# A change to a kernel

A Trainium2 kernel in raw Bass. Each change is traced through the code before it is run; then its result is given, and at the end why.

## The inputs

The reference program's inputs, by name, type and shape:

~~~text
x: float32 [4, 512, 128]
ctx_1024: float32 [4, 77, 128]
mask_BxSxS2_ff1: float32 [4, 512, 77]
mask_BxS2_bf0: bool [4, 77]
mask_BxS2_bf1: bool [4, 77]
g_xattn: float32 [4]
g_ffn: float32 [4]
L0_xattn_Wq: float32 [128, 128]
L0_xattn_bq: float32 [128]
L0_xattn_Wk: float32 [128, 128]
L0_xattn_bk: float32 [128]
L0_xattn_Wv: float32 [128, 128]
L0_xattn_bv: float32 [128]
L0_ffn_W_fc: float32 [512, 128]
L0_ffn_ln_w: float32 [512]
L0_ffn_ln_b: float32 [512]
L0_ffn_W_proj: float32 [128, 512]
L1_xattn_Wq: float32 [128, 128]
L1_xattn_bq: float32 [128]
L1_xattn_Wk: float32 [128, 128]
L1_xattn_bk: float32 [128]
L1_xattn_Wv: float32 [128, 128]
L1_xattn_bv: float32 [128]
L1_xattn_Wo: float32 [128, 128]
L1_xattn_bo: float32 [128]
L1_xattn_logit_scale: float32 [16]
L1_xattn_bias_table: float32 [257, 16]
L1_ffn_gate_w: float32 [128, 64]
L1_ffn_gate_b: float32 [64]
L1_ffn_w1: float32 [64, 128, 512]
L1_ffn_b1: float32 [64, 512]
L1_ffn_w2: float32 [64, 512, 128]
L1_ffn_b2: float32 [64, 128]
L2_xattn_ln_x_g: float32 [128]
L2_xattn_ln_x_b: float32 [128]
L2_xattn_ln_l_g: float32 [128]
L2_xattn_ln_l_b: float32 [128]
L2_xattn_qn_g: float32 [64]
L2_xattn_kn_g: float32 [64]
L2_xattn_Wq: float32 [128, 1024]
L2_xattn_Wkv: float32 [128, 2048]
L2_xattn_Wout: float32 [1024, 128]
L2_xattn_bout: float32 [128]
L2_ffn_router_w: float32 [128, 8]
L2_ffn_w1: float32 [8, 128, 352]
L2_ffn_v1: float32 [8, 128, 352]
L2_ffn_w2: float32 [8, 352, 128]
L2_ffn_bias: float32 [128]
L3_xattn_Wq: float32 [128, 128]
L3_xattn_Wk: float32 [128, 128]
L3_xattn_Wv: float32 [128, 128]
L3_xattn_Wo: float32 [128, 128]
L3_xattn_q_norm_w: float32 [8]
L3_xattn_k_norm_w: float32 [8]
L3_ffn_Wg: float32 [16, 128]
L3_ffn_We_gate: float32 [16, 64, 128]
L3_ffn_We_up: float32 [16, 64, 128]
L3_ffn_We_down: float32 [16, 128, 64]
L3_ffn_Ws_gate: float32 [256, 128]
L3_ffn_Ws_up: float32 [256, 128]
L3_ffn_Ws_down: float32 [128, 256]
L3_ffn_Wsg: float32 [1, 128]
~~~

## The kernel

This version passes the check below. Parts that the changes do not touch are left out, as marked.

~~~python
from contextlib import ExitStack, contextmanager
import concourse.bass as bass
import numpy as np
from concourse import mybir
F32 = mybir.dt.float32
BF16 = mybir.dt.bfloat16
I32 = mybir.dt.int32
U32 = mybir.dt.uint32
ALU = mybir.AluOpType
ACT = mybir.ActivationFunctionType
AX = mybir.AxisListType
B, S, D = 4, 512, 128
T = B * S
P = 128
TILES = T // P
QT = S // P
SK = 77
H, DH = 16, 8
QUAD, HQ = 4, 4
ROWS = HQ * SK
CH = 3
# ... lines 22 to 28 left out
class Core:
# ... lines 30 to 32 left out
    def sem(self, name):
        if self.phases:
            self.phases[-1].append(self.nc.alloc_semaphore(name))
            return self.phases[-1][-1]
        return self.ctx.enter_context(self.nc.semaphore(name))
# ... lines 38 to 45 left out
def load_shared(c):
# ... lines 47 to 62 left out
    loaded, got, x_in = c.sem("shared_loaded"), c.sem("shared_cast"), c.sem("x_loaded")
# ... lines 64 to 89 left out
def layer_norm(c, name, pieces, loads=None, scratch=None, eps=LN_EPS):
# ... lines 91 to 93 left out
    with ExitStack() as ctx, c.phase():
        cen = ctx.enter_context(nc.psum_tensor(name + "_cen", [P, 4, 512], F32))
        var = ctx.enter_context(nc.psum_tensor(name + "_var", [P, 4, 512], F32))
        if scratch is None:
            scratch = ctx.enter_context(nc.sbuf_tensor(name + "_scratch", [P, 6, 512], F32))
        sq, lnv, rstd = scratch[:, 0:2, :], scratch[:, 2:4, :], scratch[:, 4:6, :]
        centred, squared, var_ready, logged, rstd_ready, normed, shifted = (
            c.sem(f"{name}_{s}") for s in ("centred", "squared", "var_ready", "logged", "rstd_ready", "normed", "shifted"))
        with nc.Block() as block:
# ... lines 103 to 122 left out
            def _(act):
                def scale(i):
# ... lines 125 to 128 left out
                    nc.scalar.activation(lnv[:, i % 2, :w], var[:, i % 4, :w], ACT.Ln, bias=addend,
                                         scale=factor).then_inc(logged, 1)
                    act.wait_ge(logged, i + 1)
                    nc.scalar.activation(rstd[:, i % 2, :w], lnv[:, i % 2, :w], ACT.Exp,
                                         scale=-0.5).then_inc(rstd_ready, 1)
                nc.scalar.preload_act_table_set(LOG_EXP)
                for i, (_, _, w, _, _) in enumerate(pieces):
# ... lines 136 to 138 left out
                    nc.scalar.activation(sq[:, i % 2, :w], cen[:, i % 4, :w], ACT.Square).then_inc(squared, 1)
# ... lines 140 to 164 left out
def ternary_ffn(c, name, gate):
# ... lines 166 to 168 left out
    with ExitStack() as ctx, c.phase():
        def sb(n, shape, dt=F32):
            return ctx.enter_context(nc.sbuf_tensor(f"{name}_{n}", shape, dt))
        def ps(n, shape):
            return ctx.enter_context(nc.psum_tensor(f"{name}_{n}", shape, F32))
        def sem(n):
            return c.sem(f"{name}_{n}")
# ... lines 176 to 182 left out
        loaded, rounded, totals, summed, folded = (sem(n) for n in ("loaded", "rounded", "totals", "summed", "folded"))
# ... lines 184 to 236 left out
        (x_updated, h_ready, gelued, squared, acc_ready, mu_sq, var_made, var_log, rstd_ready, y_scaled, up_ready) = (
            sem(n) for n in ("x_updated", "h_ready", "gelued", "squared", "acc_ready", "mu_sq", "var_made", "var_log",
# ... lines 239 to 241 left out
        with nc.Block() as block:
# ... lines 243 to 264 left out
            def _(act):
                with act.Fori(0, B) as b:
# ... lines 267 to 272 left out
                    nc.scalar.activation(mu2[:, :], MU[:, :], ACT.Square, scale=1.0 / NJ).then_inc(mu_sq, 1)
                    act.wait_ge(var_made, b + 1)
                    nc.scalar.activation(lnv[:, :], v[:, :], ACT.Ln, bias=LN_EPS).then_inc(var_log, 1)
                    act.wait_ge(var_log, b + 1)
                    nc.scalar.activation(rstd[:, :], lnv[:, :], ACT.Exp, scale=-0.5).then_inc(rstd_ready, 1)
                    act.wait_ge(y_scaled, b + 1)
                    nc.scalar.activation(up[:, :], yn[:, :], ACT.Identity, bias=st[:, 8:9],
                                         scale=c.gates[:, gate:gate + 1]).then_inc(up_ready, 1)
# ... lines 281 to 295 left out
class Router:
    def __init__(self, c, ctx, name, E, weight, bias=None):
# ... lines 298 to 300 left out
        self.loaded = c.sem(name + "_loaded")
# ... lines 302 to 305 left out
def route(c, ctx, router, softmax=True):
# ... lines 307 to 309 left out
    with ExitStack() as own:
# ... lines 311 to 315 left out
        logits, made, exped, found = (c.sem(f"{name}_{n}") for n in ("logits", "made", "exped", "found"))
# ... lines 317 to 320 left out
        with nc.Block() as block:
# ... lines 322 to 329 left out
            def _(act):
                if softmax:
                    nc.scalar.preload_act_table_set(LOG_EXP)
                    act.wait_ge(made, 2)
                    nc.scalar.activation(e[:, :, :], s[:, :, :], ACT.Exp).then_inc(exped, 1)
# ... lines 335 to 362 left out
def expert_weights(c, ctx, name, E, top, place, normalise):
    nc = c.nc
    wt = ctx.enter_context(nc.sbuf_tensor(name + "_wt", [P, TILES, P], F32))
    with ExitStack() as own:
        hot = own.enter_context(nc.sbuf_tensor(name + "_hot", [P, 2, TILES, E], F32))
        r = own.enter_context(nc.sbuf_tensor(name + "_nr", [P, 2, TILES], F32))
        ready = c.sem(name + "_weights")
# ... lines 370 to 393 left out
def dense_glu_moe(c, name, gate):
# ... lines 395 to 398 left out
    with ExitStack() as ctx, c.phase():
# ... lines 400 to 402 left out
        def ps(n, shape):
            return ctx.enter_context(nc.psum_tensor(f"{name}_{n}", shape, F32))
        def sem(n):
            return c.sem(f"{name}_{n}")
# ... lines 407 to 413 left out
        (loaded, bias_made, x_updated, up_ready, hv_ready, gelued, multiplied, down_done, y_ready, w_ready, y_added,
         turned) = (sem(n) for n in ("loaded", "bias_made", "x_updated", "up_ready", "hv_ready", "gelued",
# ... lines 416 to 430 left out
        with nc.Block() as block:
# ... lines 432 to 464 left out
            def _(act):
                nc.scalar.preload_act_table_set(GELU)
                act.wait_ge(bias_made, 1)
                with act.Fori(0, B) as b:
# ... lines 469 to 473 left out
                    nc.scalar.activation(up[:, :], TR[:, :], ACT.Identity, bias=bias[:, 1:2],
                                         scale=c.gates[:, gate:gate + 1]).then_inc(up_ready, 1)
# ... lines 476 to 511 left out
def shared_moe(c, name, gate):
# ... lines 513 to 516 left out
    with ExitStack() as ctx, c.phase():
# ... lines 518 to 520 left out
        def ps(n, shape):
            return ctx.enter_context(nc.psum_tensor(f"{name}_{n}", shape, F32))
        def sem(n):
            return c.sem(f"{name}_{n}")
# ... lines 525 to 530 left out
        loaded, turned, wt_copied, sg_ready, sg_made = (
            sem(n) for n in ("loaded", "turned", "wt_copied", "sg_ready", "sg_made"))
# ... lines 533 to 540 left out
        GP, UP, BP = (ps(n, [P, 2, S]) for n in ("GP", "UP", "BP"))
        YP = ps("YP", [P, S])
# ... lines 543 to 568 left out
        x_updated, gu_ready, silued, up_mult, gated, y_ready = (
            sem(n) for n in ("x_updated", "gu_ready", "silued", "up_mult", "gated", "y_ready"))
# ... lines 571 to 618 left out
class ExpertRing:
    SLOTS, EARLY = 16, 8
    PAIRS = 32
    def __init__(self, c, ctx):
        R = self.SLOTS
        self.slots = [self.buffers(c, ctx, i) for i in range(self.EARLY)]
        self.loaded = [c.sem(f"ring_loaded{i}") for i in range(R)]
# ... lines 626 to 635 left out
def first_expert_loads(c, ring):
    c.disp = c.nc.dram_tensor("dispatched", [4096 + 3 * T, D], F32, kind="Internal").ap()
    c.rows_zeroed = c.sem("rows_zeroed")
# ... lines 639 to 644 left out
def capacity_moe(c, name, gate, ring):
    nc, d = c.nc, c.dram
    E, TOPK, CAP = 64, 3, 64
    PAIRS, R = ring.PAIRS, ring.SLOTS
# ... lines 649 to 651 left out
    with ExitStack() as whole, ExitStack() as ctx, c.phase():
# ... lines 653 to 658 left out
        b_loaded = c.sem(name + "_b_loaded")
# ... lines 660 to 669 left out
        def sem(n):
            return c.sem(f"{name}_{n}")
        slot_in = sb("slot_in", [P, TOPK * TILES], U32)
        scattered = sem("scattered")
        with ExitStack() as own:
# ... lines 675 to 685 left out
            loaded, hots, counted, exped, turned, tok_ready, slots = (
                sem(n) for n in ("loaded", "hots", "counted", "exped", "turned", "tok_ready", "slots"))
            hots_done = []
            with nc.Block() as block:
# ... lines 690 to 756 left out
                def _(act):
# ... lines 758 to 763 left out
                    nc.scalar.activation(gk[:, :, :], ge[:, :, :], ACT.Exp).then_inc(exped, 1)
# ... lines 765 to 783 left out
        (rows_in, rows_turned, buf_ready, h_ready, b_added, gelued, y_ready, y_kept, stored) = (
            sem(n) for n in ("rows_in", "rows_turned", "buf_ready", "h_ready", "b_added", "gelued", "y_ready",
                             "y_kept", "stored"))
        rows = [sem(f"rows{i}") for i in range(4)]
# ... lines 788 to 902 left out
        with ExitStack() as own:
# ... lines 904 to 906 left out
            gathered = [sem(f"gathered{g}") for g in range(G)]
            summed, back, x_updated = sem("summed"), sem("back"), sem("x_updated")
# ... lines 909 to 950 left out
def latent_attention(c, name, gate):
    nc, d = c.nc, c.dram
    NP, HD, NK = 8, 64, 5
    R = B * NP
    with ExitStack() as ctx, c.phase():
        def sb(n, shape, dt=F32):
            return ctx.enter_context(nc.sbuf_tensor(f"{name}_{n}", shape, dt))
        def ps(n, shape):
            return ctx.enter_context(nc.psum_tensor(f"{name}_{n}", shape, F32))
        def sem(n):
            return c.sem(f"{name}_{n}")
# ... lines 962 to 966 left out
        blk = sb("blk", [P, P])
        ones64 = sb("ones64", [P, HD])
        keym = sb("keym", [P, B * SK], I32)
        negQ = sb("negQ", [P, B, SK], BF16)
        rowm = sb("rowm", [P, B], I32)
# ... lines 972 to 977 left out
        sq, clip, lnn, rn = (sb(n, [P, 2, S]) for n in ("sq", "clip", "lnn", "rn"))
# ... lines 979 to 981 left out
        negm = sb("negm", [P, 2, S], BF16)
        prob = sb("prob", [P, 2 * NK, S])
        acc = sb("acc", [P, 2, S])
        lnd, rden = sb("lnd", [P, S]), sb("rden", [P, S])
# ... lines 986 to 992 stand in the diff
            for dst, src in loads:
                sp.dma_start(dst, d[src]).then_inc(loaded, 16)
            sp.dma_start(keym[:, :], d["keymask2"].partition_broadcast(P)).then_inc(loaded, 16)
        twice = (1.0 + LN_EPS, LN_EPS * LN_EPS)
        layer_norm(c, name + "_n",
                   [(c.ctxrep[:, :, 0:SK], cn[:, :], B * SK, (1.0, LN_EPS), (vec[:, 0:1], vec[:, 1:2], (vec_in, 16)))]
# ... lines 999 to 1010 stand in the diff
         den_made, den_log, den_ready, o_normed, y_ready, x_updated) = (sem(n) for n in (
            "v_ready", "v_copied", "s_ready", "s_used", "nm_made", "nm_turned", "negm_ready", "t_ready", "p_ready",
            "added", "summed", "pv_done", "den_made", "den_log", "den_ready", "o_normed", "y_ready", "x_updated"))
        FIRST_V = QT + 2 * B
        def half(h):
            return slice(HD * h, HD * h + HD)
        def width(k):
            return SK if k == 0 else P
        def keys_of(r, k):
            b, p = divmod(r, NP)
            if k == 0:
                return lambda h: knc[half(h), p, b * SK:(b + 1) * SK]
            return lambda h: kn[half(h), r % 4, (k - 1) * P:k * P]
        def values_of(r, k):
            b, p = divmod(r, NP)
            g = r // 4
            if k == 0:
                return lambda h: Vc[0:SK, b, p * P + HD * h:p * P + HD * h + HD]
            at = (p % 4) * P
            return lambda h: V[:, g % 2, k - 1, at + HD * h:at + HD * h + HD]
# ... lines 1031 to 1036 left out
        with nc.Block() as block:
            @block.tensor
            def _(pe):
                def project(g):
                    b, p = divmod(g, NP)
                    nc.tensor.matmul(QP[:, :], Wq[:, p * P:(p + 1) * P], c.xn[:, b * S:(b + 1) * S],
                                     start=True, stop=True).then_inc(q_ready, 1)
                    if g:
# ... lines 1045 to 1057 stand in the diff
                    for j in range(2):
                        p = 2 * i + j
                        mm = nc.tensor.matmul(TP[:, j, 0:B * SK], Wk[:, p * P:(p + 1) * P], cn[:, :],
                                              start=True, stop=True)
                    mm.then_inc(c_ready, 1)
                def mean_context(i):
                    pe.wait_ge(c_squared, i + 1)
                    for j in range(2):
                        mm = nc.tensor.matmul(SP[:, j, 0:B * SK], blk[:, :], prob[:, j, 0:B * SK],
                                              start=True, stop=True)
                    mm.then_inc(cs_ready, 1)
                def maxima(g, u):
                    if u == 0:
                        pe.wait_ge(q_cast, g + 1)
                        pe.wait_ge(k_cast, g + 1)
# ... lines 1073 to 1075 left out
                    if u < QT:
                        for h in range(2):
                            mm = nc.tensor.matmul(SP[:, h, :], qnb[half(h), g % 4, u * P:(u + 1) * P],
                                                  knb[half(h), g % 4, :], start=True, stop=True)
                    else:
                        for h in range(2):
                            nc.tensor.matmul(SP[:, h, 0:QT * SK].rearrange("q (t k) -> q t k", t=QT),
                                             c.onesb[half(h), :],
                                             negQ[half(h), b:b + 1, :].broadcast_to([HD, QT, SK]),
                                             start=True, stop=False, skip_group_check=True)
                        for t in range(QT):
                            for h in range(2):
                                mm = nc.tensor.matmul(SP[:, h, t * SK:(t + 1) * SK],
                                                      qnb[half(h), g % 4, t * P:(t + 1) * P],
                                                      kncb[half(h), p, b * SK:(b + 1) * SK],
# ... lines 1091 to 1097 left out
                def scores(r, k):
                    n, keys = width(k), keys_of(r, k)
                    for h in range(2):
                        if r or k:
                            pe.wait_ge(p_ready, (r * NK + k - 1) * 2 + h + 1)
                        nc.tensor.matmul(TP[0:n, h, :], keys(h), qn[half(h), r % 4, :], start=True, stop=False)
                    if k == 0:
                        pe.wait_ge(negm_ready, r + 1)
                    for h in range(2):
                        nc.tensor.matmul(TP[0:n, h, :], c.onesb[half(h), 0:n], negm[half(h), r % 2, :],
                                         start=False, stop=True).then_inc(t_ready, 1)
                def values(r, k):
                    n, of = width(k), values_of(r, k)
                    if k == 0:
                        if r:
                            pe.wait_ge(o_normed, r)
                        pe.wait_ge(v_copied, v_count(r - r % 4 - 1) if r >= 4 else FIRST_V)
                    pe.wait_ge(p_ready, (r * NK + k) * 2 + 2)
                    for h in range(2):
                        mm = nc.tensor.matmul(O[half(h), :], of(h), prob[0:n, 2 * k + h, :],
                                              start=k == 0, stop=k == NK - 1)
# ... lines 1119 to 1126 stand in the diff
                def make_values(r):
                    g, j = group(r), r % 4
                    b = g // 2
                    pe.wait_ge(q_normed, min(r + 4, R))
                    nc.tensor.matmul(QP[:, :], c.xn[:, b * S + j * P:b * S + (j + 1) * P],
                                     Wv[:, (g % 2) * S:(g % 2 + 1) * S], start=True, stop=True).then_inc(v_ready, 1)
                def output(b, bank, pairs):
                    for p in pairs:
                        pe.wait_ge(o_normed, b * NP + (p + 1 if bank is KP else NP))
                        mm = nc.tensor.matmul(bank[:, :], Wo[:, p, :], on[:, p, :], start=p == 0, stop=p == NP - 1)
# ... lines 1137 to 1155 stand in the diff
                pe.wait_ge(c_clipped, 3)
                mean_context(3)
                pe.wait_ge(q_normed, 3)
                pe.wait_ge(k_normed, 3)
                for i in range(FIRST_V):
                    if i >= 2:
                        pe.wait_ge(v_copied, i - 1)
                    bank = (QP, KP)[i % 2]
                    if i < QT:
                        mm = nc.tensor.matmul(bank[:, :], c.xn[:, i * P:(i + 1) * P], Wv[:, 0:S], start=True, stop=True)
                    else:
                        b, j = divmod(i - QT, 2)
                        mm = nc.tensor.matmul(bank[0:SK, :], cn[:, b * SK:(b + 1) * SK], Wv[:, j * S:(j + 1) * S],
                                              start=True, stop=True)
                    mm.then_inc(v_ready, 1)
                pe.wait_ge(c_clipped, 4)
                pe.wait_ge(c_cast, 4)
# ... lines 1173 to 1179 stand in the diff
                    b, p = divmod(r, NP)
                    for s in range(NK):
                        scores(r, s)
                        if s < NK - 1 and r + 1 < R:
                            maxima(r + 1, s + 1)
# ... lines 1185 to 1189 left out
                            sums(r - 1)
                        if s == 1 and r + 3 < R:
                            pe.wait_ge(v_copied, v_count(r - 1) if has_values(r - 1) else FIRST_V)
                            project(r + 3)
                        if s == 2:
# ... lines 1195 to 1220 stand in the diff
                pe.wait_ge(k_normed, R)
                output(B - 1, KP, range(NP))
            @block.scalar
            def _(act):
                def square_q(g):
                    act.wait_ge(q_ready, g + 1)
# ... lines 1227 to 1247 stand in the diff
                        act.wait_ge(cs_ready, i)
                    nc.scalar.activation(prob[:, 0:2, 0:B * SK], TP[:, :, 0:B * SK], ACT.Square).then_inc(c_squared, 1)
                def rms_context(i):
                    act.wait_ge(c_clipped, i + 1)
                    nc.scalar.activation(prob[:, 4:6, 0:B * SK], prob[:, 2:4, 0:B * SK], ACT.Ln).then_inc(c_log, 1)
# ... lines 1253 to 1255 left out
                    nc.scalar.activation(prob[:, 6:8, 0:B * SK], prob[:, 4:6, 0:B * SK], ACT.Exp,
                                         scale=-0.5).then_inc(c_rms, 1)
                def exponentials(r, k):
                    n, b = width(k), r // NP
                    for h in range(2):
# ... lines 1261 to 1267 left out
                        elif k < 4:
                            act.wait_ge(c_normed, 4)
                        nc.scalar.activation(prob[0:n, 2 * k + h, :], TP[0:n, h, :], ACT.Exp,
                                             bias=rowneg[0:n, b:b + 1] if k == 0 else 0.0).then_inc(p_ready, 1)
                def copy_values(r):
                    g, j = group(r), r % 4
                    act.wait_ge(v_ready, FIRST_V + r + 1)
                    nc.scalar.copy(V[:, g % 2, j, :], QP[:, :]).then_inc(v_copied, 1)
                def denominators(r):
                    act.wait_ge(den_made, r + 1)
                    nc.scalar.activation(lnd[:, :], DEN[:, :], ACT.Ln).then_inc(den_log, 1)
                    act.wait_ge(den_log, r + 1)
                    if r:
                        act.wait_ge(o_normed, r)
                    nc.scalar.activation(rden[:, :], lnd[:, :], ACT.Exp, scale=-1.0).then_inc(den_ready, 1)
                act.wait_ge(prep, 6)
                nc.scalar.preload_act_table_set(LOG_EXP)
                for g in range(3):
# ... lines 1286 to 1293 stand in the diff
                for r in range(R):
                    for k in range(NK):
                        exponentials(r, k)
# ... lines 1297 to 1333 stand in the diff
                    dve.wait_ge(cs_ready, i + 1)
                    if i:
                        dve.wait_ge(c_log, i)
                    nc.vector.tensor_scalar(prob[:, 2:4, 0:B * SK], SP[:, :, 0:B * SK], 1.0 / HD, 1e-16,
# ... lines 1338 to 1343 left out
                def copy_first_values(i):
                    dve.wait_ge(v_ready, i + 1)
                    bank = (QP, KP)[i % 2]
                    if i < QT:
                        ins = nc.vector.tensor_copy(V[:, 0, i, :], bank[:, :])
                    else:
                        b, j = divmod(i - QT, 2)
                        ins = nc.vector.tensor_copy(Vc[0:SK, b, j * S:(j + 1) * S], bank[0:SK, :])
                    ins.then_inc(v_copied, 1)
                def reduce(g, u):
                    dve.wait_ge(s_ready, g * NK + u + 1)
                    if u < QT:
                        nc.vector.tensor_reduce(lat[:, g % 2, 2 * u:2 * u + 2], SP[:, :, :], AX.X, ALU.max,
                                                negate=True).then_inc(s_used, 1)
                    else:
                        nc.vector.tensor_reduce(con[:, g % 2, :].rearrange("q (t h) -> q h t", h=2),
                                                SP[:, :, 0:QT * SK].rearrange("q h (t k) -> q h t k", t=QT), AX.X,
                                                ALU.max, negate=True).then_inc(s_used, 1)
                def combine(g):
# ... lines 1363 to 1365 left out
                    nc.vector.tensor_tensor(nm[:, :, 0:P:HD], lat[:, g % 2, :].rearrange("q (t h) -> q t h", h=2),
                                            con[:, g % 2, :].rearrange("q (t h) -> q t h", h=2), ALU.min).then_inc(nm_made, 1)
                def shift(g):
                    dve.wait_ge(nm_turned, g + 1)
                    nc.vector.tensor_copy(negm[:, g % 2, :], turned).then_inc(negm_ready, 1)
# ... lines 1371 to 1376 left out
                def normalise(r):
# ... lines 1378 to 1380 left out
                    nc.vector.tensor_tensor(on[:, r % NP, :], O[:, :], rden[:, :], ALU.mult).then_inc(o_normed, 1)
                def update(b, bank):
                    dve.wait_ge(y_ready, b + 1)
                    nc.vector.scalar_tensor_tensor(out=c.xT[:, b * S:(b + 1) * S], in0=bank[:, :],
# ... lines 1385 to 1387 left out
                nc.vector.tensor_scalar(cv[:, 0:1], vec[:, 4:5], HD ** -0.5, None, ALU.mult).then_inc(prep, 1)
                nc.vector.tensor_tensor(cv[:, 1:2], vec[:, 6:7], c.gates[:, gate:gate + 1], ALU.mult).then_inc(prep, 1)
                nc.vector.memset(nm[:, :, :], 0.0).then_inc(prep, 1)
                nc.vector.memset(ones64[:, :], 1.0).then_inc(prep, 1)
                nc.vector.tensor_scalar(negQ[:, :, :], keym[:, :].rearrange("p (b k) -> p b k", b=B), -NEG / HD,
                                        NEG / HD, ALU.mult, ALU.add).then_inc(prep, 1)
                nc.vector.tensor_scalar(rowneg[0:SK, :], rowm[0:SK, :], -NEG, NEG, ALU.mult, ALU.add).then_inc(prep, 1)
# ... lines 1395 to 1402 stand in the diff
                    norm_context(g)
                clip_context(3)
                norm_context(3)
                for i in range(FIRST_V):
                    copy_first_values(i)
                for u in range(NK):
                    reduce(0, u)
                combine(0)
                reduce(1, 0)
                shift(0)
# ... lines 1413 to 1432 stand in the diff
                        reduce(r + 1, 4)
                        combine(r + 1)
                    if r + 3 < R:
# ... lines 1436 to 1441 stand in the diff
                normalise(R - 1)
                update(B - 1, KP)
                dve.wait_ge(x_updated, B)
            @block.gpsimd
            def _(pool):
                def cast_q(g):
                    pool.wait_ge(q_normed, g + 1)
                    nc.gpsimd.tensor_copy(qnb[:, g % 4, :], qn[:, g % 4, :]).then_inc(q_cast, 1)
                def cast_k(g):
                    pool.wait_ge(k_normed, g + 1)
                    nc.gpsimd.tensor_copy(knb[:, g % 4, :], kn[:, g % 4, :]).then_inc(k_cast, 1)
# ... lines 1453 to 1470 left out
                                                ALU.add).then_inc(added, 1)
                for g in range(3):
                    cast_q(g)
                    cast_k(g)
# ... lines 1475 to 1485 stand in the diff
    nc, d = c.nc, c.dram
    with ExitStack() as ctx, c.phase():
        def sb(n, shape, dt=F32):
            return ctx.enter_context(nc.sbuf_tensor(f"{name}_{n}", shape, dt))
        def ps(n, shape):
            return ctx.enter_context(nc.psum_tensor(f"{name}_{n}", shape, F32))
        def sem(n):
            return c.sem(f"{name}_{n}")
# ... lines 1494 to 1515 left out
        if relbias:
# ... lines 1517 to 1522 left out
            rowm = sb("rowm", [P, B * CH], I32)
# ... lines 1524 to 1530 left out
        loaded, tall_in, bq_loaded, bq_cast = sem("loaded"), sem("tall_in"), sem("bq_loaded"), sem("bq_cast")
# ... lines 1532 to 1536 left out
        if relbias:
            loads += [(keym[:, :], d["keymask"].partition_broadcast(P)), (rowm[0:CR, :], d["rowkeymask"])]
# ... lines 1539 to 1553 left out
        TP, A = ps("TP", [P, QUAD, 512]), ps("A", [P, 2, 512])
        O, DEN = ps("O", [P, 512]), ps("DEN", [P, 512])
        turned = A[:, 0, 0:S // 2].bitcast(BF16)
        (k_ready, k_sq, k_ms, k_log, k_made, q_ready, q_sq, q_ms, q_log, q_rms, q_parts, q_added, q_made, q_cast,
         v_ready, v_made, consts, exp_scale, kb_made, masked, k_step, k_spread, tall_made) = (sem(n) for n in (
            "k_ready", "k_sq", "k_ms", "k_log", "k_made", "q_ready", "q_sq", "q_ms", "q_log", "q_rms", "q_parts",
            "q_added", "q_made", "q_cast", "v_ready", "v_made", "consts", "exp_scale", "kb_made", "masked", "k_step",
            "k_spread", "tall_made"))
        (s_ready, s_used, nm_turned, negm_ready, t_ready, t_added, p_ready, pv_done, den_log, den_ready, o_copied,
         o_normed, y_ready, up_ready, x_updated) = (sem(n) for n in (
            "s_ready", "s_used", "nm_turned", "negm_ready", "t_ready", "t_added", "p_ready", "pv_done", "den_log",
            "den_ready", "o_copied", "o_normed", "y_ready", "up_ready", "x_updated"))
# ... lines 1566 to 1571 left out
        with nc.Block() as block:
# ... lines 1573 to 1577 left out
            def _(pe):
                def maxima(b, u):
                    t, half = u // 2, u % 2
                    if u == 0:
                        pe.wait_ge(q_cast, b + 1)
# ... lines 1583 to 1585 left out
                    if u == 0 and b:
                        pe.wait_ge(negm_ready, b)
                    for j in range(2):
                        g = 2 * half + j
# ... lines 1590 to 1597 left out
                    for j in range(2):
                        g = 2 * half + j
# ... lines 1600 to 1612 left out
                def scores(n):
# ... lines 1614 to 1620 left out
                    if i == 0:
                        pe.wait_ge(negm_ready, b + 1)
# ... lines 1623 to 1625 left out
                def values(n):
# ... lines 1627 to 1632 left out
                    for g in range(QUAD):
                        nc.tensor.matmul(O[quarter(g), :], vexp[0:r, b, i * P + 32 * g:i * P + 32 * g + 32],
                                         prob[0:r, 4 * (n % 2) + g, :], start=i == 0, stop=i == CH - 1)
                    for g in range(QUAD):
                        mm = nc.tensor.matmul(DEN[quarter(g), :], c.rowmask[0:r, i, :],
                                              prob[0:r, 4 * (n % 2) + g, :], start=i == 0, stop=i == CH - 1)
                    mm.then_inc(pv_done, 1)
                def output(b):
                    pe.wait_ge(den_log, b + 1)
                    pe.wait_ge(o_normed, b + 1)
                    nc.tensor.matmul(DEN[:, :], Wo[:, :], on[:, :], start=True, stop=True).then_inc(y_ready, 1)
                pe.wait_ge(loaded, nload)
                ctxall = c.ctxrep[:, :, 0:SK]
                nc.tensor.matmul(DEN[:, 0:KV], Wk[:, :], ctxall, start=True, stop=True).then_inc(k_ready, 1)
                if rope:
                    nc.tensor.matmul(O[:, 0:KV], Wkp[:, :], ctxall, start=True, stop=True).then_inc(k_ready, 1)
                def queries(b):
                    tokens = c.xn[:, b * S:(b + 1) * S]
                    if not rope:
                        if b >= 2:
                            pe.wait_ge(q_made, b - 1)
                        nc.tensor.matmul(A[:, b % 2, :], Wq[:, :], tokens, start=True, stop=True).then_inc(q_ready, 1)
# ... lines 1655 to 1658 left out
                    nc.tensor.matmul(pair[:, 0, :], Wq[:, :], tokens, start=True, stop=True).then_inc(q_ready, 1)
                    nc.tensor.matmul(pair[:, 1, :], Wqp[:, :], tokens, start=True, stop=True).then_inc(q_ready, 1)
                def squares(b):
# ... lines 1662 to 1664 left out
                    if b >= 2:
                        pe.wait_ge(q_log, b - 1)
                    nc.tensor.matmul((DEN, O)[b % 2][:, :], blk8[:, :], rsq[:, b % 2, :], start=True,
# ... lines 1668 to 1721 left out
            def _(act):
                def exponential(n, j):
# ... lines 1724 to 1731 left out
                    nc.scalar.activation(prob[0:r, at:at + 2, :], (added if adds else TP)[0:r, 2 * j:2 * j + 2, :],
                                         ACT.Exp, bias=rowkeep[0:r, b, CH + i:CH + i + 1] if relbias else 0.0)\
                        .then_inc(p_ready, 1)
                def denominators(b):
                    act.wait_ge(pv_done, CH * b + CH)
                    nc.scalar.activation(lnd[:, :], DEN[:, :], ACT.Ln).then_inc(den_log, 1)
                    act.wait_ge(den_log, b + 1)
                    if b:
                        act.wait_ge(o_normed, b)
                    nc.scalar.activation(rden[:, :], lnd[:, :], ACT.Exp, scale=-1.0).then_inc(den_ready, 1)
                    if b < B - 1:
                        nc.scalar.copy(osb[:, :], O[:, :]).then_inc(o_copied, 1)
                def raise_by(b):
                    act.wait_ge(y_ready if wo else o_normed, b + 1)
                    if b:
                        act.wait_ge(x_updated, b)
                    nc.scalar.activation(up[:, :], DEN[:, :] if wo else on[:, :], ACT.Identity, bias=cv[:, 2:3],
                                         scale=c.gates[:, gate:gate + 1]).then_inc(up_ready, 1)
                nc.scalar.preload_act_table_set(LOG_EXP)
                act.wait_ge(loaded, nload)
                if relbias:
                    nc.scalar.activation(cv[:, 3:4], vec[:, 4:5], ACT.Exp).then_inc(exp_scale, 1)
                if rope:
                    def square(b):
                        act.wait_ge(q_ready, 2 * b + 1)
                        if b >= 2:
                            act.wait_ge(q_ms, b - 1)
                        nc.scalar.activation(rsq[:, b % 2, :], (TP if b % 2 else A)[:, 0, :],
                                             ACT.Square).then_inc(q_sq, 1)
                    def rms(b):
                        act.wait_ge(q_ms, b + 1)
                        nc.scalar.activation(rln[:, b % 2, :], (DEN, O)[b % 2][:, :], ACT.Ln,
                                             bias=DH * 1e-6).then_inc(q_log, 1)
                        act.wait_ge(q_log, b + 1)
                        if b >= 2:
                            act.wait_ge(q_made, b - 1)
                        nc.scalar.activation(rr[:, b % 2, :], rln[:, b % 2, :], ACT.Exp, scale=-0.5).then_inc(q_rms, 1)
                    act.wait_ge(k_ready, 1)
                    nc.scalar.activation(prob[:, 0, 0:KV], DEN[:, 0:KV], ACT.Square).then_inc(k_sq, 1)
                    square(0)
                    act.wait_ge(k_ms, 1)
                    nc.scalar.activation(prob[:, 1, 0:KV], TP[:, 3, 0:KV], ACT.Ln, bias=1e-6,
                                         scale=1.0 / DH).then_inc(k_log, 1)
                    act.wait_ge(k_log, 1)
                    nc.scalar.activation(prob[:, 2, 0:KV], prob[:, 1, 0:KV], ACT.Exp, scale=-0.5).then_inc(k_log, 1)
                    for b in range(1, B):
                        square(b)
                        rms(b - 1)
                    rms(B - 1)
                else:
                    act.wait_ge(k_ready, 1)
                    nc.scalar.activation(kT[:, :], DEN[:, 0:KV], ACT.Identity, bias=vec[:, 1:2]).then_inc(k_made, 1)
                    act.wait_ge(consts, 3)
                    for b in range(B):
                        act.wait_ge(q_ready, b + 1)
                        nc.scalar.activation(qT[:, b * S:(b + 1) * S], A[:, b % 2, :], ACT.Identity, bias=cv[:, 1:2],
                                             scale=cv[:, 0:1]).then_inc(q_made, 1)
# ... lines 1789 to 1791 left out
                for n in range(N):
                    b, i = divmod(n, CH)
                    exponential(n, 0)
                    if i == 0 and b:
                        denominators(b - 1)
# ... lines 1797 to 1799 left out
                denominators(B - 1)
                raise_by(B - 1)
            @block.vector
            def _(dve):
                def reduce(b, u):
                    t, half = u // 2, u % 2
                    dve.wait_ge(s_ready, b * NU + u + 1)
                    if b and u == 0:
                        dve.wait_ge(nm_turned, b)
                    nc.vector.tensor_reduce(
                        nm[:, t, 64 * half:64 * half + 64].rearrange("p (a x) -> p a x", a=2)[:, :, 0:HQ],
                        A[:, :, 0:ROWS].rearrange("p a (h k) -> p a h k", h=HQ),
                        AX.X, ALU.max, negate=True).then_inc(s_used, 1)
                def shift(b):
                    dve.wait_ge(nm_turned, b + 1)
                    nc.vector.tensor_copy(negm[:, b % 2, :], turned).then_inc(negm_ready, 1)
# ... lines 1816 to 1852 left out
                if relbias:
                    rows = rowm[0:CR, :].rearrange("p (b i) -> p b i", b=B)
# ... lines 1855 to 1864 left out
                elif rope:
                    dve.wait_ge(k_ready, 2)
                    dve.wait_ge(k_sq, 1)
                    nc.vector.scalar_tensor_tensor(out=prob[:, 3, 0:KV], in0=DEN[:, 0:KV], scalar=vec[:, 4:5],
                                                   in1=kcs[:, 0, :], op0=ALU.mult, op1=ALU.mult).then_inc(k_made, 1)
                    nc.vector.scalar_tensor_tensor(out=prob[:, 4, 0:KV], in0=O[:, 0:KV], scalar=vec[:, 5:6],
# ... lines 1871 to 1875 left out
                    dve.wait_ge(k_log, 2)
# ... lines 1877 to 1887 left out
                def rotate(b):
                    pair, i = TP if b % 2 else A, b % 2
                    dve.wait_ge(q_ready, 2 * b + 2)
# ... lines 1891 to 1897 left out
                    dve.wait_ge(q_rms, b + 1)
                    nc.vector.tensor_tensor(qT[:, b * S:(b + 1) * S], ra[:, i, :], rr[:, i, :],
                                            ALU.mult).then_inc(q_made, 1)
                def cast(b):
                    dve.wait_ge(q_made, b + 1)
                    nc.vector.tensor_copy(qb[:, b * S:(b + 1) * S], qT[:, b * S:(b + 1) * S]).then_inc(q_cast, 1)
# ... lines 1904 to 1920 left out
                reduce(0, 0)
                reduce(0, 1)
                for b in range(B):
                    spread_values(b)
                    if b < 3:
                        reduce(0, 2 * b + 2)
                        reduce(0, 2 * b + 3)
# ... lines 1928 to 1930 left out
                for n in range(N):
# ... lines 1932 to 1936 left out
                    if units:
                        reduce(b + 1, units[0])
# ... lines 1939 to 1945 left out
                nc.vector.tensor_tensor(on[:, :], O[:, :], rden[:, :], ALU.mult).then_inc(o_normed, 1)
# ... lines 1947 to 1950 left out
            def _(pool):
# ... lines 1952 to 1961 left out
                for b in range(B - 1):
                    pool.wait_ge(den_ready, b + 1)
                    pool.wait_ge(o_copied, b + 1)
                    nc.gpsimd.tensor_tensor(on[:, :], osb[:, :], rden[:, :], ALU.mult).then_inc(o_normed, 1)
# ... lines 1966 to 1968 left out
def flamingo_kernel(nc, dram, out):
    with ExitStack() as ctx:
# ... lines 1971 to 1984 left out
        stored = c.sem("stored")
# ... lines 1986 to 1990 left out
def shape_constants():
# ... lines 1992 to 2005 left out
    def rope(n, theta):
        freqs = f(theta) ** (-np.arange(0, DH, 2, dtype=f) / f(DH))
        ang = np.arange(n, dtype=f)[:, None] * freqs[None]
        half = d % DH % (DH // 2)
# ... lines 2010 to 2021 left out
def layout(i):
# ... lines 2023 to 2035 left out
    half = DH // 2
# ... lines 2037 to 2117 left out
~~~

## The check

Each version is built for the chip and then run in the instruction-level simulator with its race detector on. The run must end, and the outputs must be finite and agree with the reference within bounds. A version can fail by a data race, a semaphore race, a deadlock, NaN or inf, wrong values, a read of memory that it has not written, or a refusal by the build. The simulator fills memory that was never written with NaN and refuses most reads of bytes that still belong to an earlier tile.

## Change 1, to the kernel above

~~~diff
--- before.py
+++ after.py
@@ -986,7 +986,7 @@
         on = sb("on", [P, NP, S])
         loaded, vec_in, prep = sem("loaded"), sem("vec_in"), sem("prep")
         loads = [(Wq[:, :], "A2_Wq"), (Wk[:, :], "A2_Wk"), (Wv[:, :], "A2_Wv"), (Wo[:, :, :], "A2_Wo"),
-                 (blk[:, :], "blk64"), (rowm[0:SK, :], "rowmask2")]
+                 (rowm[0:SK, :], "rowmask2")]
         nload = 16 * (len(loads) + 1)
         def start_loads(sp):
             sp.dma_start(vec[:, :], d["A2_vec"]).then_inc(vec_in, 16)
@@ -999,12 +999,14 @@
                    + [(c.xT[:, s:s + S], c.xn[:, s:s + S], S, twice, (vec[:, 2:3], vec[:, 3:4], None))
                       for s in range(0, T, S)], start_loads, prob)
         TP, SP = ps("TP", [P, 2, S]), ps("SP", [P, 2, S])
-        O, DEN, QP, KP = (ps(n, [P, S]) for n in ("O", "DEN", "QP", "KP"))
+        MS = ps("MS", [P, 2, S])
+        DEN, O = MS[:, 0, :], MS[:, 1, :]
+        QP, KP = (ps(n, [P, S]) for n in ("QP", "KP"))
         turned = DEN[:, 0:S // 2].bitcast(BF16)
-        (q_ready, k_ready, q_squared, k_squared, qs_ready, ks_ready, q_clipped, k_clipped, q_log, k_log, q_rms, k_rms,
-         q_normed, k_normed, q_cast, k_cast) = (sem(n) for n in (
-            "q_ready", "k_ready", "q_squared", "k_squared", "qs_ready", "ks_ready", "q_clipped", "k_clipped", "q_log",
-            "k_log", "q_rms", "k_rms", "q_normed", "k_normed", "q_cast", "k_cast"))
+        (q_ready, k_ready, q_squared, k_squared, ms_ready, ms_clipped, ms_log, ms_rms, q_normed, k_normed, q_cast,
+         k_cast) = (sem(n) for n in (
+            "q_ready", "k_ready", "q_squared", "k_squared", "ms_ready", "ms_clipped", "ms_log", "ms_rms", "q_normed",
+            "k_normed", "q_cast", "k_cast"))
         (c_ready, c_squared, cs_ready, c_clipped, c_log, c_rms, c_normed, c_cast) = (sem(n) for n in (
             "c_ready", "c_squared", "cs_ready", "c_clipped", "c_log", "c_rms", "c_normed", "c_cast"))
         (v_ready, v_copied, s_ready, s_used, nm_made, nm_turned, negm_ready, t_ready, p_ready, added, summed, pv_done,
@@ -1045,13 +1047,15 @@
                         pe.wait_ge(k_normed, g)
                     nc.tensor.matmul(KP[:, :], Wk[:, p * P:(p + 1) * P], c.xn[:, b * S:(b + 1) * S],
                                      start=True, stop=True).then_inc(k_ready, 1)
-                def mean_q(g):
+                def means(g):
                     pe.wait_ge(q_squared, g + 1)
-                    nc.tensor.matmul(DEN[:, :], blk[:, :], sq[:, 0, :], start=True, stop=True).then_inc(qs_ready, 1)
-                def mean_k(g, bank=None):
-                    pe.wait_ge(k_squared, g + 1)
-                    nc.tensor.matmul((DEN if bank is None else bank)[:, :], blk[:, :], sq[:, 1, :], start=True,
-                                     stop=True).then_inc(ks_ready, 1)
+                    pe.wait_ge(k_squared, 2 * g + 2)
+                    for h in range(2):
+                        nc.tensor.matmul(MS[half(h), 0, :], ones64[half(h), :], sq[half(h), 0, :], start=True,
+                                         stop=True)
+                        mm = nc.tensor.matmul(MS[half(1 - h), 1, :], ones64[half(h), :], sq[half(h), 1, :],
+                                              start=True, stop=True)
+                    mm.then_inc(ms_ready, 1)
                 def project_context(i):
                     if i:
                         pe.wait_ge(c_normed, i)
@@ -1119,8 +1123,8 @@
                     mm.then_inc(pv_done, 1)
                 def sums(r):
                     pe.wait_ge(summed, 2 * r + 2)
-                    if r + 3 < R:
-                        pe.wait_ge(k_clipped, r + 4)
+                    if r + 1 < R:
+                        pe.wait_ge(negm_ready, r + 2)
                     for h in range(2):
                         mm = nc.tensor.matmul(DEN[half(h), :], ones64[:, :], acc[:, h, :], start=True, stop=True)
                     mm.then_inc(den_made, 1)
@@ -1137,19 +1141,17 @@
                     if p == NP - 1:
                         mm.then_inc(y_ready, 1)
                 pe.wait_ge(loaded, nload)
+                pe.wait_ge(prep, 6)
                 project(0)
                 project_context(0)
-                mean_q(0)
-                mean_k(0, O)
+                means(0)
                 mean_context(0)
                 for g in (1, 2):
                     pe.wait_ge(q_normed, g)
                     project(g)
                     project_context(g)
-                    pe.wait_ge(q_clipped, g)
-                    mean_q(g)
-                    pe.wait_ge(k_clipped, g)
-                    mean_k(g, O)
+                    pe.wait_ge(ms_clipped, g)
+                    means(g)
                     pe.wait_ge(c_clipped, g)
                     mean_context(g)
                 project_context(3)
@@ -1173,7 +1175,7 @@
                 for u in range(NK):
                     maxima(0, u)
                 maxima(1, 0)
-                pe.wait_ge(q_clipped, 3)
+                pe.wait_ge(ms_clipped, 3)
                 turn(0)
                 pe.wait_ge(c_normed, 4)
                 for r in range(R):
@@ -1195,26 +1197,26 @@
                             if r + 3 < R:
                                 if r:
                                     pe.wait_ge(den_log, r)
-                                mean_q(r + 3)
+                                    pe.wait_ge(o_normed, r)
+                                means(r + 3)
                             if p == 0 and b:
+                                if r + 3 < R:
+                                    pe.wait_ge(ms_clipped, r + 4)
                                 output(b - 1, O, range(NP))
                         if s == 3:
                             if p == 0 and b:
                                 pe.wait_ge(x_updated, b)
+                            elif r + 3 < R:
+                                pe.wait_ge(ms_clipped, r + 4)
                             for k in range(3):
                                 values(r, k)
                         if s == 4:
                             if r + 1 < R:
-                                if r + 3 < R:
-                                    pe.wait_ge(q_clipped, r + 4)
-                                else:
+                                if r + 3 >= R:
                                     pe.wait_ge(den_log, r)
                                 turn(r + 1)
                             if has_values(r):
                                 make_values(r)
-                            if r + 3 < R:
-                                pe.wait_ge(negm_ready, r + 2)
-                                mean_k(r + 3)
                 values(R - 1, 3)
                 values(R - 1, 4)
                 sums(R - 1)
@@ -1227,21 +1229,16 @@
                     nc.scalar.activation(sq[:, 0, :], QP[:, :], ACT.Square).then_inc(q_squared, 1)
                 def square_k(g):
                     act.wait_ge(k_ready, g + 1)
-                    nc.scalar.activation(sq[:, 1, :], KP[:, :], ACT.Square).then_inc(k_squared, 1)
-                def rms_q(g):
-                    act.wait_ge(q_clipped, g + 1)
-                    nc.scalar.activation(lnn[:, 0, :], clip[:, 0, :], ACT.Ln).then_inc(q_log, 1)
-                    act.wait_ge(q_log, g + 1)
+                    for h in range(2):
+                        nc.scalar.activation(sq[half(1 - h), 1, :], KP[half(h), :], ACT.Square).then_inc(k_squared, 1)
+                def rms(g):
+                    act.wait_ge(ms_clipped, g + 1)
+                    nc.scalar.activation(lnn[:, :, :], clip[:, :, :], ACT.Ln).then_inc(ms_log, 1)
+                    act.wait_ge(ms_log, g + 1)
                     if g:
                         act.wait_ge(q_normed, g)
-                    nc.scalar.activation(rn[:, 0, :], lnn[:, 0, :], ACT.Exp, scale=-0.5).then_inc(q_rms, 1)
-                def rms_k(g):
-                    act.wait_ge(k_clipped, g + 1)
-                    nc.scalar.activation(lnn[:, 1, :], clip[:, 1, :], ACT.Ln).then_inc(k_log, 1)
-                    act.wait_ge(k_log, g + 1)
-                    if g:
                         act.wait_ge(k_normed, g)
-                    nc.scalar.activation(rn[:, 1, :], lnn[:, 1, :], ACT.Exp, scale=-0.5).then_inc(k_rms, 1)
+                    nc.scalar.activation(rn[:, :, :], lnn[:, :, :], ACT.Exp, scale=-0.5).then_inc(ms_rms, 1)
                 def square_context(i):
                     act.wait_ge(c_ready, i + 1)
                     if i:
@@ -1286,8 +1283,7 @@
                     square_q(g)
                     square_k(g)
                     square_context(g)
-                    rms_q(g)
-                    rms_k(g)
+                    rms(g)
                     rms_context(g)
                 square_context(3)
                 rms_context(3)
@@ -1297,37 +1293,27 @@
                         if k == 0 and r:
                             if has_values(r - 1):
                                 copy_values(r - 1)
-                            if r + 2 < R:
-                                rms_k(r + 2)
-                        if k == 1:
-                            if r:
-                                denominators(r - 1)
-                            if r + 3 < R:
-                                square_q(r + 3)
+                            denominators(r - 1)
+                        if k == 1 and r + 3 < R:
+                            square_q(r + 3)
+                            square_k(r + 3)
                         if k == 3 and r + 3 < R:
-                            rms_q(r + 3)
-                            square_k(r + 3)
+                            rms(r + 3)
                 denominators(R - 1)
             @block.vector
             def _(dve):
-                def clip_q(g):
-                    dve.wait_ge(qs_ready, g + 1)
+                def clip_means(g):
+                    dve.wait_ge(ms_ready, g + 1)
                     if g:
-                        dve.wait_ge(q_log, g)
-                    nc.vector.tensor_scalar(clip[:, 0, :], DEN[:, :], 1.0 / HD, 1e-16, ALU.mult,
-                                            ALU.max).then_inc(q_clipped, 1)
-                def clip_k(g, bank=None):
-                    dve.wait_ge(ks_ready, g + 1)
-                    if g:
-                        dve.wait_ge(k_log, g)
-                    nc.vector.tensor_scalar(clip[:, 1, :], (DEN if bank is None else bank)[:, :], 1.0 / HD, 1e-16,
-                                            ALU.mult, ALU.max).then_inc(k_clipped, 1)
+                        dve.wait_ge(ms_log, g)
+                    nc.vector.tensor_scalar(clip[:, :, :], MS[:, :, :], 1.0 / HD, 1e-16, ALU.mult,
+                                            ALU.max).then_inc(ms_clipped, 1)
                 def norm_q(g):
-                    dve.wait_ge(q_rms, g + 1)
+                    dve.wait_ge(ms_rms, g + 1)
                     nc.vector.scalar_tensor_tensor(out=qn[:, g % 4, :], in0=QP[:, :], scalar=cv[:, 0:1],
                                                    in1=rn[:, 0, :], op0=ALU.mult, op1=ALU.mult).then_inc(q_normed, 1)
                 def norm_k(g):
-                    dve.wait_ge(k_rms, g + 1)
+                    dve.wait_ge(ms_rms, g + 1)
                     nc.vector.scalar_tensor_tensor(out=kn[:, g % 4, :], in0=KP[:, :], scalar=vec[:, 5:6],
                                                    in1=rn[:, 1, :], op0=ALU.mult, op1=ALU.mult).then_inc(k_normed, 1)
                 def clip_context(i):
@@ -1395,8 +1381,7 @@
                 dve.wait_ge(prep, 6)
                 nc.vector.tensor_scalar(c.xT[:, :], c.xT[:, :], cv[:, 1:2], None, ALU.add).then_inc(prep, 1)
                 for g in range(3):
-                    clip_q(g)
-                    clip_k(g, O)
+                    clip_means(g)
                     clip_context(g)
                     norm_q(g)
                     norm_k(g)
@@ -1413,20 +1398,15 @@
                 dve.wait_ge(prep, 7)
                 for r in range(R):
                     b, p = divmod(r, NP)
-                    if r and r + 2 < R:
-                        clip_k(r + 2)
                     if r + 1 < R:
                         reduce(r + 1, 1)
-                    if r and r + 2 < R:
-                        norm_k(r + 2)
-                    if r + 1 < R:
-                        reduce(r + 1, 2)
                     if r:
                         normalise(r - 1)
                     if r + 1 < R:
+                        reduce(r + 1, 2)
                         reduce(r + 1, 3)
                     if r + 3 < R:
-                        clip_q(r + 3)
+                        clip_means(r + 3)
                     if p == 0 and b:
                         update(b - 1, O)
                     if r + 1 < R:
@@ -1436,6 +1416,8 @@
                         norm_q(r + 3)
                     if r + 1 < R:
                         shift(r + 1)
+                    if r + 3 < R:
+                        norm_k(r + 3)
                     if r + 2 < R:
                         reduce(r + 2, 0)
                     add_last(r)
@@ -1475,11 +1457,10 @@
                     cast_context(g)
                 cast_context(3)
                 for r in range(R):
-                    if r and r + 2 < R:
-                        cast_k(r + 2)
                     add_chunks(r)
                     if r + 3 < R:
                         cast_q(r + 3)
+                        cast_k(r + 3)
                 pool.wait_ge(added, 6 * R)
 def quad_attention(c, name, gate, wq, wk, wv, bq=None, bk=None, bv=None, wo=None, bo=None,
                    mask=False, relbias=False, rope=False, more_loads=None):
~~~

### Trace

1. Diff in order.
   - `loads` loses `(blk[:, :], "blk64")`, and `nload` follows `len(loads)`.
   - PSUM: `MS` [P,2,S] replaces O and DEN, with DEN = plane 0 and O = plane 1. The q/k semaphores merge into `ms_ready`, `ms_clipped`, `ms_log`, `ms_rms`.
   - PE: `means(g)` replaces `mean_q`/`mean_k`, using ones64 on half rows. `sums` waits on `negm_ready`. The prologue waits `prep` 6. The main loop moves waits around.
   - ACT: `square_k` becomes two half writes with swapped partitions. `rms` handles both planes.
   - DVE: `clip_means` handles both planes. `normalise` and `norm_k` move.
   - Pool: `cast_k(r+3)` follows `cast_q(r+3)`.

2. PSUM space. TP 2 banks, SP 2, MS 2, QP 1, KP 1 make 8 banks of 2 KiB. This fills the 16 KiB per partition exactly, the same total as before.

3. The removed load: does any reader of `blk` remain? The allocation `blk = sb("blk", [P, P])` stays. `mean_q` and `mean_k`, which read it, are gone. But `mean_context` is unchanged: `nc.tensor.matmul(SP[:, j, 0:B * SK], blk[:, :], prob[:, j, 0:B * SK]`. It is called as `mean_context(0)`, in the loop for g = 1 and 2, and as `mean_context(3)`. So four calls read all 128 x 128 words of `blk`.

4. Who writes `blk` now? The printed writer was the DMA from `d["blk64"]` in `start_loads`, which walks `loads`. After the change, `loads` holds Wq, Wk, Wv, Wo and rowm. `start_loads` adds vec and keym. The DVE prep lines write cv, nm, ones64, negQ and rowneg. No added line writes `blk`. With 5 entries `nload` becomes 16 * 6 = 96, and 5 + keym deliver 96, so `pe.wait_ge(loaded, nload)` passes and nothing holds the read back. Some lines are left out, but all of them are unchanged, and the only printed fill of this local tensor was the deleted one.

5. When is the read met? PE order is project(0), project_context(0), means(0), mean_context(0). `means(0)` needs q_squared 1 and k_squared 2; square_q(0) and both halves of square_k(0) supply them. `mean_context(0)` waits c_squared 1, from square_context(0), next on ACT. It is reached in the prologue on every schedule.

6. Are the means values right? In square_k, KP[0:64] is squared into sq[64:128,1] and KP[64:128] into sq[0:64,1]. In means with h=0, sq[0:64,1] sums into MS[64:128,1], which is the sum of KP[64:128] squared. h=1 mirrors this. The swap restores head order. ones64[half(h), :] is [64,64] of 1.0, written by prep step 4 and covered by `pe.wait_ge(prep, 6)`. That wait cannot stick, since the printed DVE prep lines need only loads.

7. Could row tiles collide inside a MS bank? Bank 0 gets row tile 0 into partitions 0:64 and row tile 64 into 64:128. Bank 1 gets row tile 0 into 64:128 and row tile 64 into 0:64. The Trainium skill's PSUM page measures the row-tile collision per bank and 32-partition quadrant. Here the two row tiles never share a quadrant of one bank. `start=True` clears bits only in the written quadrants, and each matmul is complete by itself, so no partial sum is lost.

8. Steady state, r=0: project(3) at s=1 waits k_normed 3. ACT's square_q(3) and square_k(3) follow at k=1, giving q_squared 4 and k_squared 8. means(3) at s=2 gives ms_ready 4. DVE reaches clip_means(3) after reduce(1,3), whose maxima were issued before means(3). PE at s=3 waits ms_clipped 4 before values(0,k) overwrite O. turn(1) on DEN comes after that wait. ACT's rms(3) at k=3 needs q_normed 3 and k_normed 3, already reached. norm_q(3) then lets make_values(0) pass. No cycle.

9. r=1: sums(0) waits negm_ready 2, given by shift(1) in trip 0, so `turned` has been read before DEN is overwritten. denominators(0) on ACT needs den_made 1. PE's scores(1,1) needs only exponentials(1,0), which precedes denominators(0). normalise(0) sits after reduce(2,1), and means(4) waits den_log 1 and o_normed 1, so both planes are drained before it writes.

10. r=8: means(11), wait ms_clipped 12, output(0,O), DVE update(0), then PE waits x_updated 1 before values(8,k). DVE has clip_means(11) directly before update(0), so the order agrees. r=29 to 31: no means; turn waits den_log r, and values waits o_normed r. These close. The last output to KP waits k_normed 32, supplied by norm_k(31) in trip 28.

11. Are buffers reused safely? sq is rewritten for g after rms(g-1) waited ms_clipped g, which follows means(g-1). clip is rewritten after ms_log g, and rn after q_normed g and k_normed g. All closed.

12. Weighing. The merged mean path traces cleanly. The certain fault is `mean_context(0)` reading `blk` as its stationary operand when nothing shown writes it. The bytes are either never-written memory, filled with NaN, or leftovers of an earlier tensor, whose read the simulator refuses. Both fall under an unwritten or stale read. Were the read let through, NaN from never-written bytes would reach the context key means in `SP`, so E ranks second. The forecast is a failure at that read.

Verdict before the run: it reads memory that it has not written, or goes out of bounds (chance of passing: 4 in 100).

### Result

The version read memory that it had not written, or went out of bounds.

~~~text
RuntimeError: Attempt to read data for sbuf tensor a2_blk (id: 161) accessed memory that's potentially conflicting with
  - ring_w1_2 (line 629, 
~~~

## Why change 1 failed

Another version passed the same check. Against the failing version:

~~~diff
--- before.py
+++ after.py
@@ -986,7 +986,7 @@
         on = sb("on", [P, NP, S])
         loaded, vec_in, prep = sem("loaded"), sem("vec_in"), sem("prep")
         loads = [(Wq[:, :], "A2_Wq"), (Wk[:, :], "A2_Wk"), (Wv[:, :], "A2_Wv"), (Wo[:, :, :], "A2_Wo"),
-                 (rowm[0:SK, :], "rowmask2")]
+                 (blk[:, :], "blk64"), (rowm[0:SK, :], "rowmask2")]
         nload = 16 * (len(loads) + 1)
         def start_loads(sp):
             sp.dma_start(vec[:, :], d["A2_vec"]).then_inc(vec_in, 16)
~~~

Change 1 deletes `(blk[:, :], "blk64")` from `loads`. The old readers `mean_q` and `mean_k` are gone, since `means` uses `ones64`. But `mean_context` still issues `nc.tensor.matmul(SP[:, j, 0:B * SK], blk[:, :], prob[:, j, 0:B * SK]`, for i = 0 to 3.

The tensor is still allocated, and no printed line now writes it. `nload` follows `len(loads)` and falls from 16 * 7 = 112 to 16 * 6 = 96. The six remaining DMAs on `loaded` supply that, so `pe.wait_ge(loaded, nload)` passes and holds nothing back. PE then reaches `mean_context(0)` after `means(0)`. The message names the tensor, `a2_blk`, and an earlier holder of its bytes, `ring_w1_2`. It names no instruction, so `mean_context(0)` is the likely reader.

The deciding rule is the check's own: most reads of bytes that still belong to another tensor are refused, and this one was.

The repair's one line loads `blk` again and brings `nload` back to 112, so the existing wait covers the read. That is a cure. In the original kernel the same line, with the same wait, protected `mean_context`.

A chip would be harmed too (not run). By the code, the array would multiply the squared context keys by whatever bytes lie there, and the norms of the context keys would be wrong.

The trace in hindsight. The forecast was right, and by the real cause. Steps 3 and 4 decided it: `mean_context` keeps reading `blk`, the deleted entry was its only printed fill, and the wait shrinks to 96 along with the loads.

Step 12 left open whether the bytes were never written or left over; the message settles it as bytes tied to `ring_w1_2`. Step 4 rested partly on the left-out lines being unchanged. The pass of the other version, which differs only in the `blk` load, shows that the simulator finds no fault in the merged mean path of steps 6 to 11. It settles nothing about the chip for the row tiles in step 7.

To carry over. When a change moves some readers of a constant to another tensor and deletes its load, search for every remaining reader of the old name. A wait computed from the length of the load list shrinks with it and will not expose the gap.
